# A change to a kernel

A Trainium2 kernel in raw Bass. Each change is traced through the code before it is run; then its result is given, and at the end why.

## The inputs

From the reference program:

~~~python
kernel_name = 'mk_conv_attn_hybrid_d2_conv_nchw384_r2_b14d8f'
~~~

The reference program's inputs, by name, type and shape:

~~~text
x: float32 [4, 192, 32, 32]
L0_conv_x_proj_weight: float32 [4, 38, 192]
L0_conv_dt_projs_weight: float32 [4, 192, 6]
L0_conv_dt_projs_bias: float32 [4, 192]
L0_conv_A_logs: float32 [768, 16]
L0_conv_Ds: float32 [768]
L0_conv_ln_weight: float32 [192]
L0_conv_ln_bias: float32 [192]
L1_attn_qkv_w: float32 [576, 192]
L1_attn_qkv_b: float32 [576]
L1_attn_proj_w: float32 [192, 192]
L1_attn_proj_b: float32 [192]
L1_attn_bias_table: float32 [19, 12]
L1_ffn_gate_w: float32 [192, 4]
L1_ffn_gate_b: float32 [4]
L1_ffn_w1: float32 [4, 192, 768]
L1_ffn_b1: float32 [4, 768]
L1_ffn_w2: float32 [4, 768, 192]
L1_ffn_b2: float32 [4, 192]
~~~

## The kernel

This version passes the check below. Parts that the changes do not touch are left out, as marked.

~~~python
from contextlib import ExitStack
import concourse.bass as bass
from concourse import mybir
F32 = mybir.dt.float32
BF16 = mybir.dt.bfloat16
ALU = mybir.AluOpType
ACT = mybir.ActivationFunctionType
AX = mybir.AxisListType
NB = 4
D = 192
HC = 96
HH = WW = 32
L = HH * WW
CH = 512
K = 4
# ... lines 16 to 18 left out
DD = 8
# ... lines 20 to 22 left out
TILES = HC // DD
UNITS = 2 * K
# ... lines 25 to 27 left out
EXPERTS = 4
HID = 768
# ... lines 30 to 35 stand in the diff
def head_rows(s, b, qk, part, hg):
    lo = D * qk + 4 * DH * hg
# ... lines 38 to 40 left out
        self.eng, self.sem, self.n = eng, sem, 0
# ... lines 42 to 47 left out
def prepare(nc, w, s):
    with ExitStack() as ctx:
        def sb(name, shape, dt=F32):
            return ctx.enter_context(nc.sbuf_tensor(name, shape, dt))
        sems = []
        def sem(name):
            sems.append(nc.alloc_semaphore(name))
            return sems[-1]
# ... lines 56 to 62 left out
        mean = sb("mean", [HC, 2 * NB])
# ... lines 64 to 75 left out
        with nc.Block() as block:
# ... lines 77 to 84 left out
            def _(act):
# ... lines 86 to 103 left out
                for q in range(NB, 2 * NB):
                    nc.scalar.activation(s.X[:, q // 2, q % 2, :], s.X[:, q // 2, q % 2, :], ACT.Identity,
                                         bias=shift[:, q:q + 1], scale=rstd[:, q:q + 1])
# ... lines 107 to 110 left out
            def _(pool):
                pool.memset(s.eps5[:], 1e-5).then_inc(gp, 1)
                own = 1
                def step(ins):
# ... lines 115 to 229 left out
def scan(nc, w, s):
    with ExitStack() as ctx:
        def sb(name, shape, dt=F32):
            return ctx.enter_context(nc.sbuf_tensor(name, shape, dt))
        def sem(name):
            return ctx.enter_context(nc.semaphore(name))
        HR, DR, UR, RR = 8, 4, 4, 4
# ... lines 237 to 248 left out
        decay = sb("decay", [128, DR, L])
# ... lines 250 to 253 left out
        psU = ctx.enter_context(nc.psum_tensor("psU", [128, UR, CH], F32))
        psY = ctx.enter_context(nc.psum_tensor("psY", [128, 2, CH], F32))
        psP = ctx.enter_context(nc.psum_tensor("psP", [128, 2, CH], F32))
# ... lines 257 to 263 left out
        scan_done = sem("scan_done")
# ... lines 265 to 267 left out
        z_proj, z_taken = sem("z_proj"), sem("z_taken")
# ... lines 269 to 271 left out
        row_proj, row_taken = sem("row_proj"), sem("row_taken")
        hi_ready, rest_ready = sem("hi_ready"), sem("rest_ready")
        mid_ready, lo_ready = sem("mid_ready"), sem("lo_ready")
        xt_half = sem("xt_half")
        dtu_begun, turn_seen = sem("dtu_begun"), sem("turn_seen")
# ... lines 277 to 282 stand in the diff
            return p, f, r, p + 2 * r
        def source(nb, p):
# ... lines 285 to 287 left out
        def unit_ahead(b, ui):
            return ((b + 1) % NB,) if ui == UNITS - 1 else (b,), (ui + 1) % UNITS
# ... lines 290 to 293 left out
        def made(t):
            return POOL_TILES.index(t) + 1
        def rep_slot(ui, j):
            return (3 * ui + j) % RR
        def rep_count(b, ui, j):
            return b * (16 * 3 * UNITS // RR) + (16 * ((3 * ui + j) // RR) + 16)
        def decay_of(t, r):
            if t in POOL_TILES:
                banks = psU[:, 2 * t % UR:2 * t % UR + 2, :]
                return banks[:, ::-1, :] if r else banks
# ... lines 304 to 309 stand in the diff
                pe.sem_inc(scan_done, S0)
                pe.sem_inc(summed, 2 + START)
                for first in (y_taken, hc_ready):
                    pe.sem_inc(first, START)
# ... lines 314 to 317 left out
                def z_side(q, b, ui):
# ... lines 319 to 323 left out
                    if q == 0:
                        pe.wait_ge(row_taken, b * 4 + (2 if ui < 3 else 4 if ui < 7 else 6))
                        if p:
                            pe.wait_ge(xt_half, b * 2 + 2)
                    project(psP[0:HC, c, :], s.w_dt[:, k, h, HC * f:HC * f + HC], source(nb, p)(h, CH * c), h, z_proj)
                def row_side(q, b, ui, n):
# ... lines 330 to 333 left out
                    if q == 8:
                        pe.wait_ge(z_taken, n * 2 + 4)
                        if p:
                            pe.wait_ge(xt_half, b * 2 + 2)
                    project(psP[0:4 * N, c, :], s.w_bc[:, p, h, :], source(nb, p)(h, CH * c), h, row_proj)
                def sum_states(n, ui, pair, r, trip, c, first=None):
                    if c == 0:
                        if trip == 0 and r == 0:
                            pe.wait_ge(y_taken, pair + (1 + START))
                        pe.wait_ge(hc_ready, n * TILES + (TILES + 3 * trip + 3 + START))
# ... lines 344 to 350 left out
                for c in range(2):
                    for h in range(2):
                        project(psP[0:4 * N, c, :], s.w_bc[:, 0, h, :], source(0, 0)(h, CH * c), h, row_proj)
                pe.wait_ge(row_taken, 2)
                for c in range(2):
                    for h in range(2):
                        project(psP[0:HC, c, :], s.w_dt[:, 0, h, 0:HC], source(0, 0)(h, CH * c), h, z_proj)
                pe.wait_ge(z_taken, 2)
                for c in range(2):
                    sum_states(-1, UNITS - 1, -1, 1, 1, c, first=1)
                with pe.Fori(0, NB, 1) as b:
                    for ui in range(UNITS):
                        n = b * UNITS + ui
                        pair = b * (UNITS // 2) + ui // 2
# ... lines 365 to 367 left out
                        for t in range(TILES):
                            nq = t // NBLK
                            for c in range(2):
                                q = 2 * t + c
                                g = n * (2 * TILES) + q
                                pos = c if r == 0 else 1 - c
                                if t not in POOL_TILES:
                                    pe.wait_ge(scan_done, g + (S0 - UR + 1))
                                    pe.matmul(psU[:, q % UR, :], s.b_sel[:, r, nq, :],
# ... lines 377 to 380 left out
                                if t % 3 == 1:
                                    if t >= 7:
                                        sum_states(n, ui, pair, r, t // 3 - 2, c)
                                    elif r:
# ... lines 385 to 393 stand in the diff
                    p, f, r, k = order(nu)
                    if t in (1, 2):
                        c = t - 1
                        cs = slice(CH * c, CH * c + CH)
                        bias = s.cols[:, COL_DTB + 2 * k + f:COL_DTB + 2 * k + f + 1]
# ... lines 399 to 402 left out
                        nc.scalar.activation(dt[:, cs], psP[0:HC, c, :], ACT.Relu, bias=bias)
                        nc.scalar.activation(soft[:, cs], psP[0:HC, c, :], ACT.Abs, bias=bias).then_inc(z_taken, 1)
                    if t == 3:
                        act.wait_ge(z_taken, n1 * 2 + 2)
                        nc.scalar.activation(soft[:], soft[:], ACT.Exp, scale=-1.0).then_inc(exp_own, 1)
                        act.wait_ge(exp_own, n1 + 1)
                        nc.scalar.activation(soft[:], soft[:], ACT.Ln, bias=s.one[0:HC, :]).then_inc(log_ready, 1)
                def row_evict(c, m):
                    act.wait_ge(row_proj, m * 2 + (c + 1))
                    nc.scalar.copy(rows[0:4 * N, CH * c:CH * c + CH], psP[0:4 * N, c, :]).then_inc(row_taken, 1)
                def row_hi(p, m):
                    act.wait_ge(row_taken, m * 2 + 2)
# ... lines 415 to 418 left out
                def row_side(t, b, ui):
                    if ui in (2, 6):
# ... lines 421 to 426 left out
                        if t == 8:
                            last = b * UNITS if p else b * UNITS + 4
                            act.wait_ge(scan_done, last * (2 * TILES) + S0)
# ... lines 430 to 433 left out
                def read_y(n, pair, b, ui):
                    p, f, r, k = order(ui)
                    if p == 0:
                        nc.scalar.activation(s.Y[:, b, f, :], s.X[:, b, f, :], ACT.Identity,
                                             scale=s.d_sum[:, f:f + 1]).then_inc(y_begun, 1)
                    act.wait_ge(summed, n * SUB + (2 * SUB + 1 + START))
                    act.wait_ge(y_added, pair + (2 + START))
                    nc.scalar.copy(y_new, psY[0:HC, :, :].rearrange("p c l -> p (c l)")).then_inc(y_taken, 1)
                nc.scalar.preload_act_table_set("natural_log_exp_and_others")
# ... lines 443 to 449 left out
                with act.Fori(0, NB, 1) as b:
                    for ui in range(UNITS):
                        n = b * UNITS + ui
                        p, f, r, k = order(ui)
                        for t in range(TILES):
# ... lines 455 to 458 left out
                            if t in POOL_TILES:
                                act.wait_ge(scan_done, n * (2 * TILES) + (2 * t + 2 - UR + S0))
                            else:
                                act.wait_ge(scan_done, n * (2 * TILES) + (2 * t + 2 - 2 * DR + S0))
                            nc.scalar.activation(decay_of(t, r), dt_rep[:, rep_slot(ui, j), :].rearrange("p (c l) -> p c l", c=2), ACT.Exp,
                                                 scale=s.a_neg[:, col:col + 1]).then_inc(decay_ready, 1)
                            z_side(t, unit_ahead(b, ui)[1], n + 1)
                            row_side(t, b, ui)
                            if t == 7 and r == 0:
                                read_y(n - 1, b * (UNITS // 2) + ui // 2 - 1, b if ui else (b + (NB - 1)) % NB, (ui - 1) % UNITS)
                            if ui == UNITS - 1 and t in (5, 6):
                                h = t - 5
                                act.wait_ge(dtu_ready, n + 1)
# ... lines 472 to 478 stand in the diff
                pool.sem_inc(du_ready, START)
                def increment(n, b, ui, t):
# ... lines 481 to 484 left out
                    if made(t) == MADE and ui % 2 == 0:
                        pool.wait_ge(y_added, b * (UNITS // 2) + (ui // 2 + 2 + START))
                        pool.sem_inc(du_begun, 1)
                    pool.wait_ge(dtu_in[rep_slot(ui, j)], rep_count(b, ui, j))
                    pool.tensor_tensor(du[:, made(t) - 1, :], dtu_rep[:, rep_slot(ui, j), :], b_rep[:], ALU.mult
                                       ).then_inc(du_ready, 1)
                def add_y(n, pair, b, ui):
# ... lines 492 to 497 left out
                    y = s.Y[:, b, f, :]
                    if p == 0:
                        pool.tensor_tensor(y, y, y_new, ALU.add).then_inc(y_added, 1)
                    else:
                        yt = y.rearrange("p (h w) -> p w h", h=HH)
                        pool.tensor_tensor(yt, yt, y_new.rearrange("p (w h) -> p w h", w=WW), ALU.add).then_inc(y_added, 1)
                pool.memset(hs[:], 0.0).then_inc(hc_ready, TILES)
                with pool.Fori(0, NB, 1) as b:
                    for ui in range(UNITS):
                        n = b * UNITS + ui
# ... lines 508 to 510 left out
                        for t in range(TILES):
# ... lines 512 to 514 left out
                            pool.wait_ge(scan_done, n * (2 * TILES) + (2 * t + 2 + S0))
                            h = hs[:, h_slot(ui, t), :]
                            pool.tensor_tensor(h, h, c_rep[:, nq, :], ALU.mult).then_inc(hc_ready, 1)
# ... lines 518 to 550 left out
            def _(v):
# ... lines 552 to 563 left out
                v.tensor_tensor(rows[R_ROWS, :], rows[B_ROWS, :], b_stack[B_ROWS, 0, :], ALU.subtract).then_inc(rest_ready, 1)
# ... lines 565 to 568 left out
                v.tensor_tensor(dt[:], dt[:], soft[:], ALU.add).then_inc(dt_ready, 1)
                v.wait_ge(dt_ready, 1)
                v.tensor_tensor(soft[:], dt[:], s.X[:, 0, 0, :], ALU.mult).then_inc(dtu_ready, 1)
# ... lines 572 to 574 left out
                with v.Fori(0, NB, 1) as b:
                    for ui in range(UNITS):
                        n = b * UNITS + ui
                        p, f, r, k = order(ui)
                        product(n, ui, 0, b)
                        for q in range(2 * TILES):
                            t = q // 2
                            g = n * (2 * TILES) + q
                            if q + 1 < 2 * TILES and (q + 1) // 2 not in POOL_TILES:
# ... lines 584 to 589 left out
                            if q % 2 == 0:
                                v.wait_ge(decay_ready, n * TILES + (t + 1))
# ... lines 592 to 595 left out
                            if q % 2:
                                v.wait_ge(scan_done, g + S0)
                            cs = slice(CH * pos, CH * pos + CH)
                            h, da, db = hs[:, h_slot(ui, t), cs], decay_of(t, r)[:, pos, :], psU[:, q % UR, :]
# ... lines 600 to 604 left out
                                init = 0.0
                            else:
# ... lines 607 to 612 stand in the diff
                    sp.dma_start(s.dt_dram[par, i], tile[:]).then_inc(done, 16)
                def spread_rows(i, par, rep, landed, ui, j):
                    src = s.dt_dram[par, i, BLK * j:BLK * j + BLK, :].unsqueeze(1).broadcast_to([BLK, 4, L])
# ... lines 616 to 620 left out
                def load_c(ui, nq):
                    p, f, r, k = order(ui)
                    src = s.bc_dram[p, 1].rearrange("(r q n) l -> r n q l", r=2, q=4)[r, nq]
                    sp.dma_start(c_rep[:, nq, :], src.unsqueeze(0).broadcast_to([BLK, 4, L])).then_inc(c_in[nq], 16)
                def load_b(ui):
                    p, f, r, k = order(ui)
                    src = s.bc_dram[p, 0].rearrange("(r q n) l -> r n q l", r=2, q=4)[r, SUB - 1]
                    sp.dma_start(b_rep[:], src.unsqueeze(0).broadcast_to([BLK, 4, L])).then_inc(b_in, 16)
                def store_c(p):
                    sp.dma_start(s.bc_dram[p].rearrange("i n l -> (i n) l"), rows[0:4 * N, :]).then_inc(c_stored, 16)
                sp.wait_ge(row_taken, 2)
# ... lines 632 to 647 left out
                with sp.Fori(0, NB, 1) as b:
                    for ui in range(UNITS):
# ... lines 650 to 652 left out
                        def c_free(nq):
                            sp.wait_ge(hc_ready, n * TILES + (3 * nq + 3 + TILES + START))
# ... lines 655 to 705 left out
def layer_norm(nc, s, src, dst, tag, after=None):
    with ExitStack() as ctx:
        def sb(name, shape, dt=F32):
            return ctx.enter_context(nc.sbuf_tensor(tag + name, shape, dt))
        def sem(name):
            return ctx.enter_context(nc.semaphore(tag + name))
# ... lines 712 to 717 left out
        centred, normed = sem("centred"), sem("normed")
        squared, log_ready, dev_ready = sem("squared"), sem("log_ready"), sem("dev_ready")
        both_ready, sq_ready = sem("both_ready"), sem("sq_ready")
        STEPS = 2 * NB
# ... lines 722 to 799 left out
def mid(nc, w, s):
    with ExitStack() as ctx:
        def sb(name, shape, dt=F32):
            return ctx.enter_context(nc.sbuf_tensor(name, shape, dt))
        def sem(name):
            return ctx.enter_context(nc.semaphore(name))
        SLOTS, RING, VRING, NORMS = 4, 4, 2, 4
        MT = 2 * D // 128
        GROUPS = 2 * MT
        NQ = GROUPS * NB
        V_OF = ((0, 1), (2,), (3,), (4, 5), (6,), (7,))
        Z = sb("Zq", [HC, 2, 2, L])
        raw = sb("raw", [HC, 2, 2, L])
# ... lines 813 to 837 left out
        sq_ready, var_ready, log_ready, dev_ready, normed = (
            sem("sq_ready"), sem("var_ready"), sem("log_ready"), sem("dev_ready"), sem("normed"))
        gelu_done, x_added = sem("gelu_done"), sem("x_added")
# ... lines 841 to 844 left out
        own_v, corner, corner_turned, corner_own, corner_taken, corner_split, corner_in = (
# ... lines 846 to 876 stand in the diff
                def load_x(b):
                    sp.dma_start(raw[:, b % 2, :, :], w.x[b].rearrange("(f p) h w -> p f (h w)", p=HC)).then_inc(x_in[b % 2], 16)
# ... lines 879 to 883 left out
                load_x(0)
                sp.dma_start(p_rows[:], w.projw.rearrange("(m p) d -> p m d", p=HC)).then_inc(p_in, 16)
                sp.dma_start(last_row[:], w.table[18:19, :].broadcast_to([19, HEADS])).then_inc(last_in, 16)
# ... lines 887 to 889 left out
                sp.dma_start(vb[:], w.qkvb[2 * D:3 * D].rearrange("(o d) -> o d", o=1).broadcast_to([128, D])).then_inc(vb_in, 16)
                load_x(1)
# ... lines 892 to 900 stand in the diff
                    sp.dma_start(s.qk_dram[b, :, 128 * m:128 * m + 128, CH * c:CH * c + CH].rearrange("a p l -> p a l"),
                                 parts[:, i % SLOTS, :, :]).then_inc(stored[i % SLOTS], 16)
                    if i == GROUPS:
                        sp.wait_ge(pool_ready, 4)
                        for k, rows in enumerate((s.first_rows, s.last_rows)):
                            for part in range(QPART):
                                sp.dma_start(rows[19 * part:19 * part + 19, :], pick[:, k, :]).then_inc(corner_in, 16)
                    if i == GROUPS + 1:
                        sp.wait_ge(corner_split, 1)
                        for k, stack in enumerate((s.corner_q, s.corner_k)):
# ... lines 911 to 913 left out
                    at = i - (GROUPS + 2)
                    if at == 0:
                        for k in range(SLOTS):
                            sp.wait_ge(stored[k], 16 * len(range(k, GROUPS, SLOTS)))
# ... lines 918 to 920 left out
                for k in range(SLOTS):
                    sp.wait_ge(stored[k], 16 * len(range(k, NQ, SLOTS)))
# ... lines 923 to 938 stand in the diff
                def low_part(i):
# ... lines 940 to 951 stand in the diff
                pool.wait_ge(pool_ready, 2)
# ... lines 953 to 1006 stand in the diff
                        t = pe.transpose(ps_v[:, g // 2, D * (g % 2) + HC * f:D * (g % 2) + HC * f + HC],
                                         p_pad[:, f, g, :, :].rearrange("p j c -> p (j c)"), s.ident[0:HC, 0:HC])
# ... lines 1009 to 1033 stand in the diff
                            pe.wait_ge(q_taken, i - RING + 1)
                        for h in range(2):
# ... lines 1036 to 1038 left out
                        for j in V_OF[x]:
                            if nv >= VRING:
                                pe.wait_ge(v_taken, nv - VRING + 1)
                            for h in range(2):
                                t = pe.matmul(ps_v[:, nv % VRING, 0:D], Z[:, b % 2, h, 128 * j:128 * j + 128],
# ... lines 1044 to 1093 stand in the diff
                    nc.scalar.activation(val[:, i % SLOTS, :], ps_w[:, i % RING, :], ACT.Identity,
                                         bias=qb[:, m:m + 1], scale=scl[:, m:m + 1]).then_inc(q_taken, 1)
                    act.wait_ge(q_taken, i + 1)
                    if i >= SLOTS:
                        act.wait_ge(stored[i % SLOTS], 16 * (i // SLOTS))
# ... lines 1099 to 1120 stand in the diff
                    v.tensor_tensor(z, z, work[:, n % NORMS, 1, :].unsqueeze(1).broadcast_to([HC, 2, CH]), ALU.mult
# ... lines 1122 to 1132 stand in the diff
                v.memset(scl[:, 2:3], 1.0).then_inc(own_v, 1)
                v.wait_ge(p_in, 16)
                v.wait_ge(pool_ready, 1)
                for f in range(2):
                    v.tensor_copy(p_pad[:, f, :, :, 0:DH].rearrange("p g j c -> p (g j) c"),
# ... lines 1138 to 1145 stand in the diff
                        t = v.tensor_copy(w_qkv[:, f, 3 * HC * g:3 * HC * g + 3 * HC], ps_w[0:HC, 2 * f + g, 0:3 * HC])
                t.then_inc(w_taken, 1)
                v.wait_ge(tab_in, 16)
                v.wait_ge(last_in, 16)
                v.tensor_copy(corners[:, 0, :, :], hankel[:].rearrange("p e h -> p h e")[:, :, ::-1]).then_inc(corner, 1)
# ... lines 1151 to 1163 stand in the diff
                own = Own(v, corner_own)
                v.wait_ge(corner_turned, 1)
# ... lines 1166 to 1170 left out
                for i in range(NQ):
                    b, x = i // GROUPS, i % GROUPS
                    for j in V_OF[x]:
                        v.wait_ge(v_proj, nv + 1)
                        v.tensor_tensor(s.V[:, b, j, :, :], ps_v[:, nv % VRING, 0:D].rearrange("p (h d) -> p h d", d=DH),
                                        vb[:].rearrange("p (h d) -> p h d", d=DH), ALU.add).then_inc(v_taken, 1)
                        nv += 1
                    v.wait_ge(hi_ready, i + 1)
                    if i >= SLOTS:
# ... lines 1180 to 1188 stand in the diff
                            if part == QPART - 1:
                                m.then_inc(corner_split, 1)
                            else:
                                own(m)
                                own.wait()
                                own(v.tensor_tensor(corners[:], corners[:], corner_parts[:, :, part, :, :], ALU.subtract))
                                own.wait()
def attention(nc, w, s):
    with ExitStack() as ctx:
        def sb(name, shape, dt=F32):
            return ctx.enter_context(nc.sbuf_tensor(name, shape, dt))
        def sem(name):
            return ctx.enter_context(nc.semaphore(name))
        KQ = DH * len(Q_PARTS)
        KM = KQ + QPART
        NHG = 3
        GH = 4
        KT = L // 128
# ... lines 1207 to 1251 left out
        def ahead(qc, kt, before):
# ... lines 1253 to 1257 left out
        with nc.Block() as block:
# ... lines 1259 to 1316 left out
            def _(pe):
# ... lines 1318 to 1374 left out
                def half_of(b, hg, qc, before):
                    half = b * (2 * NHG) + (2 * hg + qc)
# ... lines 1377 to 1382 left out
                    for kt in range(KT):
                        sl = half * KT + kt
                        if kt:
                            late = (sl - 1, hg, kt - 1, half)
                        else:
                            late = (sl - 1, before[1], KT - 1, half - 1) if before else None
# ... lines 1389 to 1413 left out
                half = NB * 2 * NHG - 1
# ... lines 1415 to 1419 left out
            def _(act):
# ... lines 1421 to 1432 left out
                def half_of(b, hg, qc, before):
                    half = b * (2 * NHG) + (2 * hg + qc)
# ... lines 1435 to 1457 left out
                half = NB * 2 * NHG - 1
# ... lines 1459 to 1462 left out
            def _(v):
# ... lines 1464 to 1486 left out
                def half_of(b, hg, qc, before):
                    half = b * (2 * NHG) + (2 * hg + qc)
# ... lines 1489 to 1547 left out
def experts(nc, w, s):
    with ExitStack() as ctx:
        def sb(name, shape, dt=F32):
            return ctx.enter_context(nc.sbuf_tensor(name, shape, dt))
        def sem(name):
            return ctx.enter_context(nc.semaphore(name))
# ... lines 1554 to 1581 left out
        with nc.Block() as block:
# ... lines 1583 to 1651 left out
            def _(act):
                act.wait_ge(own, 2)
                nc.scalar.activation(pr[:], pr[:], ACT.Exp).then_inc(exp_ready, 1)
                with act.Fori(0, NB, 1) as b:
                    for c in range(2):
                        for e in range(EXPERTS):
                            n = b * (2 * EXPERTS) + (c * EXPERTS + e)
                            act.wait_ge(b1_turned, 2)
                            for i, t in enumerate(TURN):
# ... lines 1661 to 1663 left out
                                nc.scalar.activation(hid[:, e % 2, t, :], psH[:, t, :], ACT.Gelu,
                                                     bias=b1[:, HT * e + t:HT * e + t + 1]).then_inc(h_done, 1)
            @block.vector
            def _(v):
                chain = Own(v, own)
                def step(ins):
# ... lines 1670 to 1728 left out
def program(nc, ins, out):
# ... lines 1730 to 1733 left out
    with ExitStack() as ctx:
        def sb(name, shape, dt=F32):
            return ctx.enter_context(nc.sbuf_tensor(name, shape, dt))
        s = Views()
        s.Y = sb("Y", [HC, NB, 2, L])
# ... lines 1739 to 1741 left out
        s.average = sb("average", [HC, HC])
        s.sum_sel = sb("sum_sel", [128, 128])
        s.one = sb("one", [128, 1])
        s.eps5 = sb("eps5", [128, 1])
# ... lines 1746 to 1750 left out
        with ExitStack() as c2:
            def sb2(name, shape, dt=F32):
                return c2.enter_context(nc.sbuf_tensor(name, shape, dt))
# ... lines 1754 to 1762 left out
        with ExitStack() as c2:
            def sb2(name, shape, dt=F32):
                return c2.enter_context(nc.sbuf_tensor(name, shape, dt))
# ... lines 1766 to 1776 left out
        with ExitStack() as c2:
            def sb2(name, shape, dt=F32):
                return c2.enter_context(nc.sbuf_tensor(name, shape, dt))
# ... lines 1780 to 1812 left out
~~~

## The check

Each version is built for the chip and then run in the instruction-level simulator with its race detector on. The run must end, and the outputs must be finite and agree with the reference within bounds. A version can fail by a data race, a semaphore race, a deadlock, NaN or inf, wrong values, a read of memory that it has not written, or a refusal by the build. The simulator fills memory that was never written with NaN and refuses most reads of bytes that still belong to an earlier tile. The race detector takes semaphore waits and drains, with what follows from them, as order. Queue order serves between TensorE's matmuls and transposes, except in the row-tile case below; on another engine it does not order a compute instruction's write after an earlier compute instruction's read, whatever the distance. It also counts as data races, when nothing orders them, two engines on one PSUM bank and 32-partition quadrant, reads included; two matmuls from different row tiles of one tiling mode into one bank and quadrant; and two Pool instructions in which different Q7 cores both read or both write the same 16 partitions, the cores being counted from each operand's start partition. A wait on an engine's compute instruction covers its earlier compute instructions. Most reads of SBUF or PSUM bytes last written under another tensor's name are refused, padding included.

## Change 1, to the kernel above

~~~diff
--- before.py
+++ after.py
@@ -30,6 +30,7 @@
 HT = HID // 128
 TAIL = D - 128
 START = 1
+NORMED_IN_SCAN = 3
 COL_DTB, COL_DS, COL_LNW, COL_LNB, COL_Q, COL_K, COL_PB = 0, 8, 16, 18, 20, 22, 24
 NCOL = 26
 Q_PARTS, K_PARTS = [0, 0, 1, 1, 0, 2], [0, 1, 0, 1, 2, 0]
@@ -277,6 +278,9 @@
         alone, y_added, add_begun = sem("alone"), sem("y_added"), sem("add_begun")
         y_begun = sem("y_begun")
         b_in, du_ready, du_begun = sem("b_in"), sem("du_ready"), sem("du_begun")
+        t_mean, t_centred, t_squared, t_var = sem("t_mean"), sem("t_centred"), sem("t_squared"), sem("t_var")
+        t_log, t_dev, t_normed = sem("t_log"), sem("t_dev"), sem("t_normed")
+        TAIL_STEPS = 2 * NORMED_IN_SCAN
         S0 = 2 * DR + START
         def order(ui):
             p, f, r = ui // 4, ui // 2 % 2, ui % 2
@@ -304,6 +308,10 @@
             return decay[:, t % DR, :].rearrange("p (c l) -> p c l", c=2)
         def h_slot(ui, t):
             return (TILES * ui + t) % HR
+        def tail_rows(m):
+            return s.Y[:, m // 2, :, CH * (m % 2):CH * (m % 2) + CH]
+        def tail_work(m):
+            return decay[0:HC, m % DR, :].rearrange("p (f l) -> p f l", f=2)
         with nc.Block() as block:
             @block.tensor
             def _(pe):
@@ -385,9 +393,39 @@
                                         sum_states(n - 1, ui - 1, pair, 0, t // 3 + 2, c)
                                     else:
                                         sum_states(n - 1, (ui - 1) % UNITS, pair - 1, 1, t // 3 + 2, c)
-                for trip in (2, 3):
+                def tail_mean(m):
+                    if m >= 2:
+                        pe.wait_ge(t_centred, m - 1)
+                    for f in range(2):
+                        t = pe.matmul(psP[0:HC, m % 2, :], s.average[:], tail_rows(m)[:, f, :], start=(f == 0), stop=(f == 1))
+                    t.then_inc(t_mean, 1)
+                def tail_variance(m):
+                    pe.wait_ge(t_squared, m + 1)
+                    if m >= 2:
+                        pe.wait_ge(t_log, m - 1)
+                    for f in range(2):
+                        t = pe.matmul(psU[0:HC, m % 2, :], s.average[:], tail_work(m)[:, f, :], start=(f == 0), stop=(f == 1))
+                    t.then_inc(t_var, 1)
+                def last_sums(trip):
                     for c in range(2):
                         sum_states(NB * UNITS - 1, UNITS - 1, NB * UNITS // 2 - 1, 1, trip, c)
+                pe.wait_ge(z_taken, (NB * UNITS + 1) * 2)
+                pe.wait_ge(row_taken, (2 * NB + 1) * 2)
+                pe.wait_ge(y_added, (NB - 1) * (UNITS // 2) + 1 + START)
+                tail_mean(0)
+                tail_mean(1)
+                pe.wait_ge(scan_done, NB * UNITS * 2 * TILES + S0)
+                tail_mean(2)
+                tail_variance(0)
+                last_sums(2)
+                tail_mean(3)
+                tail_variance(1)
+                last_sums(3)
+                for m in range(4, TAIL_STEPS):
+                    tail_mean(m)
+                    tail_variance(m - 2)
+                tail_variance(TAIL_STEPS - 2)
+                tail_variance(TAIL_STEPS - 1)
             @block.scalar
             def _(act):
                 def z_side(t, nu, n1):
@@ -472,7 +510,30 @@
                                 nc.scalar.copy(xt[:, h, :].rearrange("p (w h) -> p w h", w=WW),
                                                s.X[:, (b + 1) % NB, h, :].rearrange("p (h w) -> p w h", h=HH)
                                                ).then_inc(xt_half, 1)
+                def tail_square(m):
+                    act.wait_ge(t_centred, m + 1)
+                    if m >= DR:
+                        act.wait_ge(t_normed, m - DR + 1)
+                    nc.scalar.activation(tail_work(m), tail_rows(m), ACT.Square).then_inc(t_squared, 1)
+                def tail_invert(m):
+                    act.wait_ge(t_var, m + 1)
+                    d = tail_work(m)[:, 0, :]
+                    nc.scalar.activation(d, psU[0:HC, m % 2, :], ACT.Ln, bias=s.eps5[0:HC, :]).then_inc(t_log, 1)
+                    act.wait_ge(t_log, m + 1)
+                    nc.scalar.activation(d, d, ACT.Exp, scale=-0.5).then_inc(t_dev, 1)
+                tail_square(0)
+                tail_square(1)
+                tail_invert(0)
+                tail_square(2)
+                tail_invert(1)
+                tail_square(3)
                 read_y(NB * UNITS - 1, NB * UNITS // 2 - 1, NB - 1, UNITS - 1)
+                for m in range(4, TAIL_STEPS):
+                    tail_invert(m - 2)
+                    tail_square(m)
+                tail_invert(TAIL_STEPS - 2)
+                tail_invert(TAIL_STEPS - 1)
+                nc.scalar.preload_act_table_set("gelu_and_others")
             @block.gpsimd
             def _(pool):
                 pool.sem_inc(y_added, 1 + START)
@@ -607,6 +668,18 @@
                                 at = CH - 1 if r == 0 else CH
                                 init = hs[:, h_slot(ui, t), at:at + 1]
                             v.tensor_tensor_scan(h, da, db, init, ALU.mult, ALU.add).then_inc(scan_done, 1)
+                for m in range(TAIL_STEPS + 2):
+                    if m < TAIL_STEPS:
+                        v.wait_ge(t_mean, m + 1)
+                        y = tail_rows(m)
+                        v.tensor_tensor(y, y, psP[0:HC, m % 2, :].unsqueeze(1).broadcast_to([HC, 2, CH]), ALU.subtract
+                                        ).then_inc(t_centred, 1)
+                    if m >= 2:
+                        v.wait_ge(t_dev, m - 1)
+                        v.wait_ge(t_centred, m - 1)
+                        y = tail_rows(m - 2)
+                        v.tensor_tensor(y, y, tail_work(m - 2)[:, 0, :].unsqueeze(1).broadcast_to([HC, 2, CH]), ALU.mult
+                                        ).then_inc(t_normed, 1)
             @block.sync
             def _(sp):
                 def store(i, par, tile, done):
@@ -846,31 +919,20 @@
             sem("own_v"), sem("corner"), sem("corner_turned"), sem("corner_own"), sem("corner_taken"),
             sem("corner_split"), sem("corner_in"))
         stored = [sem(f"stored{i}") for i in range(SLOTS)]
-        FIRST = {(0, 0): 0, (0, 1): 1, (1, 0): 2, (1, 1): 3, (0, 2): 4, (0, 3): 5}
-        for b in range(NB - 1):
-            for kind, ahead in ((0, 2), (1, 1)):
-                for c in range(2):
-                    if b + ahead < NB:
-                        FIRST[kind, 2 * (b + ahead) + c] = len(FIRST)
+        LAST = NB - 1
+        STEPS = [(1, 0), (1, 1), (1, 2), (1, 3), (0, 2 * LAST), (0, 2 * LAST + 1)] + [(1, c) for c in range(4, 2 * NB)]
+        LAUNCH = {(1, 2): -1, (1, 3): 2, (0, 2 * LAST): 3, (0, 2 * LAST + 1): 4}
+        LAUNCH.update({(1, c): GROUPS * (c // 2 - 1) + (2 if c % 2 else -1) for c in range(4, 2 * NB)})
+        GELU_AT = GROUPS * (LAST - 2) + 4
+        MEAN, VAR, CENTRE, SCALE, SQUARE, INVERT, SUM = 3, 5, 2, 4, 3, 4, 3
         def half(t, c, ring):
             return t[:, c // 2 % ring, :, CH * (c % 2):CH * (c % 2) + CH]
         def norm_out(kind, c):
             return half(Z, c, 2) if kind else half(s.Y, c, NB)
-        def norm_steps(b, x, first, second):
-            if b == 0 and x < 2:
-                second(0, 2 + x)
-            if b + 2 < NB:
-                if x < 2:
-                    first(0, 2 * (b + 2) + x)
-                if x in (2, 3):
-                    second(0, 2 * (b + 2) + x - 2)
-            if b + 1 < NB:
-                if x in (3, 4):
-                    first(1, 2 * (b + 1) + x - 3)
-                if x in (4, 5):
-                    second(1, 2 * (b + 1) + x - 4)
-        def gelu_at(b, x):
-            return b + 1 < NB and x == (0 if b else 1)
+        def at_slot(g, lag, do):
+            for n, step in enumerate(STEPS):
+                if LAUNCH.get(step) == g - lag:
+                    do(n, *step)
         with nc.Block() as block:
             @block.sync
             def _(sp):
@@ -892,9 +954,10 @@
                 for i in range(NQ):
                     b, x = i // GROUPS, i % GROUPS
                     c, m = x // MT, x % MT
-                    if x == 5 and b + 2 < NB:
-                        sp.wait_ge(x_added, 2 * (b + 1))
-                        load_x(b + 2)
+                    if i == 1:
+                        for late in (2, 3):
+                            sp.wait_ge(x_added, 2 * (late - 1))
+                            load_x(late)
                     sp.wait_ge(lo_ready, i + 1)
                     sp.wait_ge(mid_ready, i + 1)
                     sp.wait_ge(hi_ready, i + 1)
@@ -923,16 +986,14 @@
                 sp.wait_ge(corner_in, 4 * QPART * 16)
             @block.gpsimd
             def _(pool):
-                def add_halves(kind, c):
-                    n = FIRST[kind, c]
+                def add_halves(n, kind, c):
                     if n >= NORMS:
                         pool.wait_ge(normed, n - NORMS + 1)
                     if kind:
-                        pool.wait_ge(x_added, 2 * (c // 2) + 2)
+                        pool.wait_ge(x_added, c + 1)
                     y = half(s.Y, c, NB)
                     pool.tensor_tensor(work[:, n % NORMS, 0, :], y[:, 0, :], y[:, 1, :], ALU.add).then_inc(both_ready, 1)
-                def add_squares(kind, c):
-                    n = FIRST[kind, c]
+                def add_squares(n, kind, c):
                     pool.wait_ge(squared, n + 1)
                     q = work[:, n % NORMS, :, :]
                     pool.tensor_tensor(q[:, 0, :], q[:, 0, :], q[:, 1, :], ALU.add).then_inc(sq_ready, 1)
@@ -940,12 +1001,13 @@
                     pool.wait_ge(mid_ready, i + 1)
                     pool.tensor_tensor(parts[:, i % SLOTS, 2, :], rest[:, i % SLOTS, :], parts[:, i % SLOTS, 1, :],
                                        ALU.subtract).then_inc(lo_ready, 1)
-                add_halves(0, 0)
-                add_halves(0, 1)
                 pool.memset(p_pad[:], 0.0).then_inc(pool_ready, 1)
                 pool.memset(pick[:], 0.0).then_inc(pool_ready, 1)
-                add_squares(0, 0)
-                add_squares(0, 1)
+                for c in range(2):
+                    add_halves(c, 1, c)
+                for c in range(2):
+                    add_squares(c, 1, c)
+                add_halves(2, 1, 2)
                 pool.wait_ge(corner, 2)
                 pool.affine_select(out=corners[:, 0, :, :], in_=corners[:, 0, :, :], compare_op=ALU.is_ge, fill=0.0, base=0,
                                    pattern=[[0, HEADS], [1, 19]], channel_multiplier=-1).then_inc(corner, 1)
@@ -953,54 +1015,32 @@
                 for i, base in enumerate((0, 128 - 19)):
                     pool.affine_select(out=pick[:, i, :], in_=pick[:, i, :], compare_op=ALU.not_equal, fill=1.0, base=base,
                                        pattern=[[-1, 128]], channel_multiplier=1).then_inc(pool_ready, 1)
-                add_halves(1, 0)
-                add_halves(1, 1)
-                add_squares(1, 0)
-                add_halves(0, 2)
-                add_squares(1, 1)
-                add_halves(0, 3)
-                add_squares(0, 2)
-                add_squares(0, 3)
-                for b in range(NB):
-                    for x in range(GROUPS):
-                        i = b * GROUPS + x
-                        if b + 2 < NB:
-                            if x < 2:
-                                add_halves(0, 2 * (b + 2) + x)
-                            if x in (1, 2):
-                                add_squares(0, 2 * (b + 2) + x - 1)
-                        if i:
-                            low_part(i - 1)
-                        if b + 1 < NB:
-                            if x in (4, 5):
-                                add_squares(1, 2 * (b + 1) + x - 4)
-                            if x in (3, 4):
-                                add_halves(1, 2 * (b + 1) + x - 3)
+                for i in range(NQ):
+                    at_slot(i, SUM, add_squares)
+                    at_slot(i, 0, add_halves)
+                    if i:
+                        low_part(i - 1)
                 low_part(NQ - 1)
             @block.tensor
             def _(pe):
-                def mean(kind, c):
-                    n = FIRST[kind, c]
+                def mean(n, kind, c):
                     pe.wait_ge(both_ready, n + 1)
                     if n:
                         pe.wait_ge(centred, n)
                     pe.matmul(ps_mean[:, :], s.average[:], work[:, n % NORMS, 0, :], start=True, stop=True).then_inc(mean_ready, 1)
-                def variance(kind, c):
-                    n = FIRST[kind, c]
+                def variance(n, kind, c):
                     pe.wait_ge(sq_ready, n + 1)
                     if n:
                         pe.wait_ge(log_ready, n)
                     pe.matmul(ps_var[:, :], s.average[:], work[:, n % NORMS, 0, :], start=True, stop=True).then_inc(var_ready, 1)
-                mean(0, 0)
-                mean(0, 1)
+                for c in range(2):
+                    mean(c, 1, c)
                 pe.wait_ge(w_in, 16)
                 for m in range(6):
                     for f in range(2):
                         t = pe.transpose(ps_w[0:HC, 2 * f + m // 3, HC * (m % 3):HC * (m % 3) + HC],
                                          w_rows[:, m, HC * f:HC * f + HC], s.ident[0:HC, 0:HC])
                 t.then_inc(w_turned, 1)
-                variance(0, 0)
-                variance(0, 1)
                 pe.wait_ge(padded, 1)
                 for g in range(3):
                     for f in range(2):
@@ -1009,25 +1049,23 @@
                 pe.wait_ge(qb_in, 16)
                 t = pe.transpose(ps_v[:, 1, D:D + MT], q_rows[:], s.ident[0:MT, 0:MT])
                 t.then_inc(p_turned, 1)
+                for c in range(2):
+                    variance(c, 1, c)
                 pe.wait_ge(w_taken, 1)
                 pe.wait_ge(corner, 3)
                 for h in range(HEADS):
                     t = pe.transpose(ps_w[0:19, RING - 1, 19 * h:19 * h + 19], corners[:, 0, h, :], s.ident[0:19, 0:19])
                 t.then_inc(corner_turned, 1)
-                mean(1, 0)
-                mean(1, 1)
-                variance(1, 0)
-                mean(0, 2)
-                variance(1, 1)
-                mean(0, 3)
                 pe.wait_ge(p_taken, 1)
                 nv = 0
                 for b in range(NB):
                     for x in range(GROUPS):
                         i = b * GROUPS + x
                         c, m = x // MT, x % MT
+                        at_slot(i, MEAN, mean)
+                        at_slot(i, VAR, variance)
                         if x % MT == 0:
-                            pe.wait_ge(normed, FIRST[1, 2 * b + c] + 1)
+                            pe.wait_ge(normed, STEPS.index((1, 2 * b + c)) + 1)
                         if i == RING - 1:
                             pe.wait_ge(corner_taken, 1)
                         if i >= RING:
@@ -1044,50 +1082,43 @@
                                               w_qkv[:, h, 2 * D:3 * D], start=(h == 0), stop=(h == 1))
                             t.then_inc(v_proj, 1)
                             nv += 1
-                        norm_steps(b, x, mean, variance)
             @block.scalar
             def _(act):
-                def square(kind, c):
-                    n = FIRST[kind, c]
+                def square(n, kind, c):
                     act.wait_ge(centred, n + 1)
                     nc.scalar.activation(work[:, n % NORMS, :, :], norm_out(kind, c), ACT.Square).then_inc(squared, 1)
-                def invert(kind, c):
-                    n = FIRST[kind, c]
+                def invert(n, kind, c):
                     act.wait_ge(var_ready, n + 1)
                     d = work[:, n % NORMS, 1, :]
                     nc.scalar.activation(d, ps_var[:, :], ACT.Ln, bias=s.eps5[0:HC, :]).then_inc(log_ready, 1)
                     act.wait_ge(log_ready, n + 1)
                     nc.scalar.activation(d, d, ACT.Exp, scale=-0.5).then_inc(dev_ready, 1)
                 def gelu(b):
-                    act.wait_ge(normed, FIRST[0, 2 * b + 1] + 1)
+                    if b == LAST:
+                        act.wait_ge(normed, STEPS.index((0, 2 * b + 1)) + 1)
                     for f in range(2):
                         nc.scalar.activation(s.Y[:, b, f, :], s.Y[:, b, f, :], ACT.Gelu,
                                              bias=s.cols[:, COL_LNB + f:COL_LNB + f + 1],
                                              scale=s.cols[:, COL_LNW + f:COL_LNW + f + 1]).then_inc(gelu_done, 1)
-                    nc.scalar.preload_act_table_set("natural_log_exp_and_others")
                 def middle_part(i):
                     act.wait_ge(rest_ready, i + 1)
                     nc.scalar.copy(parts[:, i % SLOTS, 1, :], rest[:, i % SLOTS, :]).then_inc(mid_ready, 1)
+                for b in range(LAST):
+                    gelu(b)
                 nc.scalar.preload_act_table_set("natural_log_exp_and_others")
-                square(0, 0)
-                square(0, 1)
-                invert(0, 0)
-                invert(0, 1)
-                gelu(0)
-                square(1, 0)
-                square(1, 1)
-                invert(1, 0)
+                square(0, 1, 0)
+                square(1, 1, 1)
                 act.wait_ge(p_turned, 1)
                 nc.scalar.copy(s.w_proj[:, 0:2, :], ps_v[:, 0, 0:2 * D].rearrange("p (g d) -> p g d", g=2))
                 nc.scalar.copy(s.w_proj[:, 2, :], ps_v[:, 1, 0:D])
                 nc.scalar.copy(qb[:], ps_v[:, 1, D:D + MT]).then_inc(p_taken, 1)
-                square(0, 2)
-                invert(1, 1)
-                square(0, 3)
+                invert(0, 1, 0)
+                invert(1, 1, 1)
                 act.wait_ge(own_v, 2)
                 for i in range(NQ):
                     b, x = i // GROUPS, i % GROUPS
                     m = x % MT
+                    at_slot(i, SQUARE, square)
                     if i >= SLOTS:
                         act.wait_ge(rest_ready, i - SLOTS + 1)
                     act.wait_ge(q_proj, i + 1)
@@ -1099,22 +1130,21 @@
                     nc.scalar.copy(parts[:, i % SLOTS, 0, :], val[:, i % SLOTS, :]).then_inc(hi_ready, 1)
                     if i:
                         middle_part(i - 1)
-                    norm_steps(b, x, square, invert)
-                    if gelu_at(b, x):
-                        gelu(b + 1)
+                    at_slot(i, INVERT, invert)
+                    if i == GELU_AT:
+                        gelu(LAST)
+                        nc.scalar.preload_act_table_set("natural_log_exp_and_others")
                 middle_part(NQ - 1)
             @block.vector
             def _(v):
-                def centre(kind, c):
-                    n = FIRST[kind, c]
+                def centre(n, kind, c):
                     v.wait_ge(mean_ready, n + 1)
                     if kind and c >= 4:
                         v.wait_ge(v_proj, 8 * (c // 2 - 1))
                         v.wait_ge(q_proj, GROUPS * (c // 2 - 1))
                     v.tensor_tensor(norm_out(kind, c), half(s.Y, c, NB), ps_mean[:, :].unsqueeze(1).broadcast_to([HC, 2, CH]),
                                     ALU.subtract).then_inc(centred, 1)
-                def scale(kind, c):
-                    n = FIRST[kind, c]
+                def scale(n, kind, c):
                     v.wait_ge(dev_ready, n + 1)
                     v.wait_ge(centred, n + 1)
                     z = norm_out(kind, c)
@@ -1122,11 +1152,10 @@
                                     ).then_inc(normed, 1)
                 def add_x(b):
                     v.wait_ge(x_in[b % 2], 16 * (b // 2 + 1))
-                    for f in range(2):
-                        v.wait_ge(gelu_done, 2 * b + f + 1)
-                        v.tensor_tensor(s.Y[:, b, f, :], raw[:, b % 2, f, :], s.Y[:, b, f, :], ALU.add).then_inc(x_added, 1)
-                centre(0, 0)
-                centre(0, 1)
+                    v.wait_ge(gelu_done, 2 * b + 2)
+                    for c in range(2):
+                        y = half(s.Y, 2 * b + c, NB)
+                        v.tensor_tensor(y, half(raw, 2 * b + c, 2), y, ALU.add).then_inc(x_added, 1)
                 v.memset(scl[:, 0:1], DH ** -0.5)
                 v.memset(scl[0:64, 1:2], DH ** -0.5)
                 v.memset(scl[64:128, 1:2], 1.0)
@@ -1138,8 +1167,9 @@
                                   p_rows[:, f, :].rearrange("p (g c) -> p g c", c=DH))
                     t = v.tensor_copy(p_pad[:, f, 0, 0, DH:DH + 1], s.cols[:, COL_PB + f:COL_PB + f + 1])
                 t.then_inc(padded, 1)
-                scale(0, 0)
-                scale(0, 1)
+                add_x(0)
+                for c in range(2):
+                    centre(c, 1, c)
                 v.wait_ge(w_turned, 1)
                 for f in range(2):
                     for g in range(2):
@@ -1151,13 +1181,9 @@
                 v.wait_ge(corner, 1)
                 v.tensor_tensor(corners[:, 0, :, :], corners[:, 0, :, :], last_row[:].unsqueeze(2).broadcast_to([19, HEADS, 19]),
                                 ALU.subtract).then_inc(corner, 1)
-                add_x(0)
-                centre(1, 0)
-                centre(1, 1)
-                scale(1, 0)
-                centre(0, 2)
-                scale(1, 1)
-                centre(0, 3)
+                for c in range(2):
+                    scale(c, 1, c)
+                add_x(1)
                 v.wait_ge(p_taken, 1)
                 v.wait_ge(own_v, 1)
                 v.tensor_tensor(qb[:], qb[:], scl[:], ALU.mult).then_inc(own_v, 1)
@@ -1180,9 +1206,12 @@
                         v.wait_ge(lo_ready, i - SLOTS + 1)
                     v.tensor_tensor(rest[:, i % SLOTS, :], val[:, i % SLOTS, :], parts[:, i % SLOTS, 0, :],
                                     ALU.subtract).then_inc(rest_ready, 1)
-                    if x and gelu_at(b, x - 1):
-                        add_x(b + 1)
-                    norm_steps(b, x, centre, scale)
+                    at_slot(i, CENTRE, centre)
+                    at_slot(i, SCALE, scale)
+                    if i == 1:
+                        add_x(2)
+                    if i == GELU_AT:
+                        add_x(LAST)
                     if i == 2:
                         for part in range(QPART):
                             m = v.tensor_copy(corner_parts[:, :, part, :, :], corners[:])
~~~

### Trace

1. Hunks, in order.
   - `NORMED_IN_SCAN = 3` is added.
   - scan gains seven semaphores `t_*` and TAIL_STEPS = 6.
   - `tail_rows(m)` is a half of s.Y[m//2]. `tail_work(m)` is decay[0:96, m%4].
   - The PE tail writes psP and psU banks m%2 around `last_sums`, which replaces the loop over trips 2 and 3.
   - The ACT tail squares and inverts around the last `read_y`, then preloads the gelu set.
   - The vector tail centres and scales s.Y in place.
   - mid drops FIRST for STEPS, LAUNCH and lags. Only batch 3 keeps a kind-0 norm there.
   - The x loads move to i==1, `add_x` goes by column half, and the GELUs of batches 0..2 go first.

2. Is psP free when `tail_mean(0)` writes it? z_taken rises twice per unit, by the Abs after its Relu: 2 + 32*2 = 66, and the wait is (32+1)*2 = 66. Row evictions give 2 at the start and 4 per batch, so 18, and the wait is (8+1)*2 = 18. Both are full totals, so every ACT read of psP is over. `tail_mean(2)` reuses bank 0 and waits t_centred 1; `tail_mean(5)` waits 4, which is centre(3). Those reads are finished.

3. Is Y complete when the means read it? The wait is y_added >= 3*4+1+START = 13+START. y_added starts at 1+START. `read_y` runs once with pair -1, and `increment` at b=0, ui=0 waits 2+START, so the dummy pair also adds one. After pair k the value is k+3+START, so 13+START covers only pairs up to 10, while batch 2 ends with pair 11. Steps 0 and 1 read batch 0 (pairs 0..3) and steps 2 and 3 read batch 1 (up to 7). Step 4 is the first to read batch 2. It is issued after `last_sums(3)`, whose hc_ready wait names a Pool product of the last unit, and that covers Pool's earlier add of pair 11. The short constant does no harm. The last add goes to Y[3], which the tail never touches.

4. psU and decay. `tail_variance(0)` follows `pe.wait_ge(scan_done, NB * UNITS * 2 * TILES + S0)`, the full total, so both the b_sel products and the POOL_TILES decays in psU have been consumed. Variance m waits t_log m-1, the Ln of m-2. `tail_square(0)` writes decay slot 0 after t_centred 1, and that vector instruction comes after all scans. `tail_square(4)` waits t_normed 1 and square 5 waits 2: the scale of the slot's last user. The Exp waits for its own Ln through t_log. The matmuls use the partition group 0..95 and start each group with start=True. The Ln reads psU and writes SBUF, which is legal.

5. Vector tail, by hand.
   - m=0 and m=1 centre. m=2 centres 2, then scales 0 after t_dev 1 and t_centred 1. m=6 and m=7 only scale 4 and 5.
   - PE's read of Y precedes the centre through t_mean. ACT's Square precedes the scale through t_squared, t_var and t_dev.
   - The operands of each scale start at partition 0, so no quadrants differ.

6. Does the tail lock?
   - PE goes mean 0, 1, scan total, mean 2, variance 0, sums 2, mean 3, variance 1, sums 3, mean 4, variance 2, and so on.
   - ACT goes square 0, 1, invert 0, square 2, invert 1, square 3, read_y, invert 2, square 4.
   - Square 3 needs centre 3, which stands behind scale 0, which needs invert 0, which needs variance 0: all are earlier.
   - `read_y` needs `last_sums(3)`, and PE reaches that with only square 1.
   - Variance 4 needs square 4, which needs t_normed 1, already given.
   - Could the scans need `last_sums`? Tile 11 reuses the hs slot of tile 3, which belongs to trip 1, and trip 1 is issued inside the loop at t=10. Trips 2 and 3 hold tiles 6..11, whose slots only a following unit would overwrite.

7. Arithmetic of the tail: average times y0 plus average times y1 equals the mid form, average times (y0+y1). The same holds for squares. Then exp(-0.5 ln(var+eps)) lands in `tail_work[:, 0]`, the plane that the scale reads. Batches 0..2 are therefore normalised before mid applies the affine inside Gelu.

8. mid's table. MT=3, GROUPS=6, NQ=24. STEPS n=2..9 launch at -1, 2, 3, 4, 5, 8, 11, 14; n=0 and 1 are in the prologue. GELU_AT = 10. Every engine meets n in rising order.

9. mid prologue: Pool blocks in `add_halves(2, 1, 2)` on x_added 3, ahead of its corner select. Can the vector engine reach `add_x(1)` first? It needs scale 0 and 1, so invert 0 and 1, so variance 0 and 1. PE issues these before `pe.wait_ge(corner, 3)`, and Pool's squares for 0 and 1 are already issued. ACT's p_turned comes before the variances on PE. Variance 1 waits log_ready 1 from invert 0, which needs only variance 0. So `add_x(1)` runs and Pool goes on.

10. Steady state for launch L: halves at Pool L, centre at the end of vector L+2, mean at the start of PE L+3, square and sum at the start of L+3, variance at the start of PE L+5, invert and scale at the end of L+4. PE may run one iteration ahead: its second V tile in x=0 or 3 needs v_taken of a tile from iteration i-1, and q_taken lags four. Its `normed` gates at i=6, 9, 12, 15, 18, 21 want n=2, 3, 6, 7, 8, 9, whose scales end at 3, 6, 9, 12, 15, 18. No gate waits on a later variance.

11. Rings in mid. Halves for n=6 at g=5 wait normed 3, and scale 2 ended at 3. n=7 at 8 waits 4, from iteration 6. ps_mean and ps_var keep `centred` >= n and `log_ready` >= n. Z: centre for c=4 waits v_proj 8 and q_proj 6; for c=6, 16 and 12 at vector 13; PE has issued those by then.

12. x and GELU. `load_x(2)` waits x_added 2 and `load_x(3)` waits 4, so both raw slots have been read. `add_x(2)` at i=1 waits x_in 32; SP gets there after storing i=0, whose low part Pool issues at its i=1 from ACT's middle part 0. Nothing there depends on the end of vector 1. gelu(3) waits normed 6, scale 5, at iteration 8. `add_x(3)` waits gelu_done 8. Halves n=8 wait x_added 7 and n=9 wait 8. x_added c+1 names exactly half c, because `add_x` now covers both f planes per half. The centre's re-read of Y follows through both_ready and mean_ready.

13. Tables: gelu is loaded for the first three, natural_log_exp before `square(0, 1, 0)`, and reloaded after gelu(3); the inverts of n=7, n=8 and n=9 come later. Added SBUF and PSUM space is zero. The semaphore total stands in omitted lines.

14. Weighing: no fault was found. The riskiest new access is PE's read of Y batch 2 in `tail_mean(4)` under a y_added constant one short; the hc_ready wait in `last_sums(3)` closes it. What risk remains lies in omitted lines. The forecast is a pass.

Verdict before the run: it passes the check (chance of passing: 86 in 100).

### Result

The version passed the check. It also gave the right result on a Trainium2 chip.

## Why change 1 passed

A near version deadlocked:

~~~text
DeadlockException: Deadlock detected!
simulate(): machine quiescent with 24 timeline(s) still parked — deadlock:
  core 0 I-5594: parked on SemWait { wait: SyncWait { sync_type: semaphore, id: 186, ant_name: Some("qlo"), wait_mode: sem_ge_imm, wait_value: Some(1), wait_reg: None }, receive_overhead_ns: 0 }
  core 0 I-5760: parked on SemWait { wait: SyncWait { sync_type: semaphore, id: 165, ant_name: Some("squared"), wait_mode: sem_ge_imm, wait_value: Some(1), wait_reg: None }, receive_overhead_ns: 35 }
[cut]
~~~

From that version to this one:

~~~diff
--- before.py
+++ after.py
@@ -1034,4 +1034,6 @@
                         pe.wait_ge(log_ready, n)
                     pe.matmul(ps_var[:, :], s.average[:], work[:, n % NORMS, 0, :], start=True, stop=True).then_inc(var_ready, 1)
+                for c in range(2):
+                    mean(c, 1, c)
                 pe.wait_ge(w_in, 16)
                 for m in range(6):
@@ -1048,4 +1050,6 @@
                 t = pe.transpose(ps_v[:, 1, D:D + MT], q_rows[:], s.ident[0:MT, 0:MT])
                 t.then_inc(p_turned, 1)
+                for c in range(2):
+                    variance(c, 1, c)
                 pe.wait_ge(w_taken, 1)
                 pe.wait_ge(corner, 3)
@@ -1053,8 +1057,4 @@
                     t = pe.transpose(ps_w[0:19, RING - 1, 19 * h:19 * h + 19], corners[:, 0, h, :], s.ident[0:19, 0:19])
                 t.then_inc(corner_turned, 1)
-                for c in range(2):
-                    mean(c, 1, c)
-                for c in range(2):
-                    variance(c, 1, c)
                 pe.wait_ge(p_taken, 1)
                 nv = 0
~~~

The rule comes from the code: each engine runs its prologue in order, so PE must issue the first two `mean` and `variance` calls before it waits for results that depend on them.

In the near version both pairs stood after `pe.wait_ge(w_taken, 1)` and `pe.wait_ge(corner, 3)`. That closes at least two cycles.
- The vector engine stops in `centre` on mean_ready before it copies out `w_qkv` and raises w_taken. PE waits for w_taken before any mean.
- Pool stops in `add_squares(c, 1, c)` at `pool.wait_ge(squared, n + 1)`, before the `affine_select` that raises corner to 3. PE also waits for that before any mean.

The message shows a timeline parked on "squared" at 1. That is likely Pool's first `add_squares`. The PE and vector waits are not in the part printed.

Here the means come before `pe.wait_ge(w_in, 16)` and the variances after `t.then_inc(p_turned, 1)` but before both waits. The second placement matters too. Variance 1 waits for log_ready 1, and ACT reaches `invert(0, 1, 0)` only after `act.wait_ge(p_turned, 1)`. In the kernel before the change, `mean(0, 0)`, `mean(0, 1)` and their variances likewise stood before w_taken and corner.

The trace in hindsight. The forecast was right. Step 9 decided it: it put variances 0 and 1 ahead of `pe.wait_ge(corner, 3)` and found that p_turned comes before them. It left out the means' place and the w_taken cycle between PE and the vector engine. Step 14 ranked a Y read as riskiest instead.

The recount agrees on 66 and 18, launches -1, 2, 3, 4, 5, 8, 11, 14, GELU_AT 10, gates n = 2, 3, 6, 7, 8, 9, and the y_added wait covering pairs only up to 10. Step 3's order of Pool's add before the last product rests on left-out lines, as does the semaphore total in step 13. The pass settles both for the checker.

To carry over. When a change reorders prologue work over several in-order engines, list each engine's waits in order and check that every producer is issued before its own engine waits on anything that depends on it, for each pair of engines and not only the one that looks tightest.
